# A change to a kernel

A Trainium2 kernel in Tile. Each change is traced through the code before it is run; then its result is given, and at the end why.

## The inputs

From the reference program:

~~~python
kernel_name = 'mk_decoder_postln_d1_seqx_r4_1e8efe'
~~~

The reference program's inputs, by name, type and shape:

~~~text
x: float32 [16, 112, 1024]
ctx_4096: float32 [16, 375, 1024]
L0_attn_w_gate: float32 [2752, 1024]
L0_attn_w_up: float32 [2752, 1024]
L0_attn_w_down: float32 [1024, 2752]
L0_xattn_Wq: float32 [1024, 1024]
L0_xattn_Wk: float32 [1024, 256]
L0_xattn_Wv: float32 [1024, 256]
L0_xattn_Wo: float32 [1024, 1024]
L0_ffn_qweight: int32 [1024, 128]
L0_ffn_qscale: float32 [8, 1024]
L0_ffn_qzeros: int32 [8, 1024]
~~~

## The kernel

This version passes the check below. Parts that the changes do not touch are left out, as marked.

~~~python
from collections import deque
from contextlib import ExitStack
import concourse.bass as bass
import concourse.tile as tile
from concourse import mybir
from concourse.bass import ds, ts
from concourse.masks import make_identity
from concourse._compat import with_exitstack
F32 = mybir.dt.float32
BF16 = mybir.dt.bfloat16
I32 = mybir.dt.int32
U16 = mybir.dt.uint16
AF = mybir.ActivationFunctionType
ALU = mybir.AluOpType
AX = mybir.AxisListType
PSUM = bass.MemoryType.PSUM
DRAM = bass.MemoryType.DRAM
P = 128
B, S, D = 16, 112, 1024
NT = B * S
TT = NT // P
KC = D // P
FF = 2752
TOPK = FF // 2
SK = 375
KP, NKP = 125, 3
NH, NKV, HD = 32, 8, 32
REP = NH // NKV
KVD = NKV * HD
GB = 2
GT = GB * S
NG = 8
# ... lines 33 to 42 stand in the diff
    mv = pool.tile([P, 2], F32, tag="ln_mv", name="ln_mv")
    rstd = pool.tile([P, 1], F32, tag="ln_rstd", name="ln_rstd")
    for i in range(2):
        nc.vector.bn_stats(st[:n, i, :], y[:, ts(i, D // 2)])
    nc.vector.bn_aggr(mv[:n], st[:n].rearrange("p a b -> p (a b)"))
# ... lines 48 to 292 stand in the diff
    ) as pool2:
        q = pool.tile([P, D], I32, tag="q", name="q_sb")
        zi = pool.tile([P, D], I32, tag="zi", name="zi_sb")
        sc = pool.tile([P, D], F32, tag="sc", name="sc_sb")
        zf = pool.tile([P, D], F32, tag="zf", name="zf_sb")
        nc.gpsimd.dma_start(q, qw)
        n = P // NG
        for g in range(NG):
            nc.gpsimd.dma_start(zi[ts(g, n), :], qz[g : g + 1, :].to_broadcast([n, D]))
            nc.gpsimd.dma_start(sc[ts(g, n), :], qs[g : g + 1, :].to_broadcast([n, D]))
        nc.vector.tensor_copy(zf, zi)
        for j in range(8):
            b = pool2.tile([P, D], I32, tag="b", name=f"b_{j}")
            f = pool2.tile([P, D], F32, tag="f", name=f"f_{j}")
            nc.vector.tensor_scalar(b, q, 4 * j, 15, ALU.logical_shift_right, ALU.bitwise_and)
            nc.vector.tensor_tensor(f, b, zf, ALU.subtract)
            nc.vector.tensor_tensor(w_sb[:, j, :], f, sc, ALU.mult)
def attention_and_ffn(nc, tc, ident, ident_b, negh, x1_d, k_d, v_d, wq, wo, qw, qs, qz, out):
    with ExitStack() as ctx:
        const = ctx.enter_context(tc.tile_pool(name="a_const", bufs=1))
        wq_sb = const.tile([P, KC, D], F32, tag="wq", name="wq_sb")
        wo_sb = const.tile([P, KC, D], F32, tag="wo", name="wo_sb")
        wf_sb = const.tile([P, 8, D], BF16, tag="wf", name="wf_sb")
        for i in range(4):
            nc.sync.dma_start(wq_sb[:, :, ts(i, D // 4)], wq[:, :, ts(i, D // 4)])
        unpack_weight(nc, tc, wf_sb, qw, qs, qz)
        ld = ctx.enter_context(tc.tile_pool(name="a_ld", bufs=2))
        work = ctx.enter_context(tc.tile_pool(name="a_work", bufs=2))
        small = ctx.enter_context(tc.tile_pool(name="a_small", bufs=3))
        ps_s = ctx.enter_context(tc.tile_pool(name="ps_s", bufs=2, space=PSUM))
        ps = ctx.enter_context(tc.tile_pool(name="ps", bufs=3, space=PSUM))
        ps_o = ctx.enter_context(tc.tile_pool(name="ps_o", bufs=1, space=PSUM))
        x1T, qT = {}, {}
        def q_rows(g, bb):
            if bb == 0:
                x1T[g] = work.tile([P, KC, GT], F32, tag="x1T", name=f"x1T_{g}", bufs=1)
                qT[g] = work.tile([P, KC, GT], F32, tag="qT", name=f"qT_{g}")
            xr = ld.tile([S, D], F32, tag="xr", name=f"xr_{g}_{bb}", bufs=1)
            nc.sync.dma_start(xr, x1_d[ds((g * GB + bb) * S, S), :])
            for k0 in range(0, KC, 4):
                pt = ps.tile([P, 4, S], F32, tag="ps", name=f"xrT_{g}_{bb}_{k0}")
                for k in range(4):
                    nc.tensor.transpose(pt[:, k, :], xr[:, ts(k0 + k, P)], ident[:S, :S])
                nc.scalar.copy(x1T[g][:, k0 : k0 + 4, ts(bb, S)], pt)
        def q_chunk(g, mc):
            pq = ps.tile([P, 512], F32, tag="ps", name=f"pq_{g}_{mc}")
            for kc in range(KC):
                nc.tensor.matmul(
                    pq[:, :GT], wq_sb[:, kc, ts(mc, P)], x1T[g][:, kc, :],
                    start=(kc == 0), stop=(kc == KC - 1),
                )
            nc.scalar.mul(qT[g][:, mc, :], pq[:, :GT], SCALE)
        def q_steps(g):
            return [lambda bb=bb: q_rows(g, bb) for bb in range(GB)] + [
                lambda mc=mc: q_chunk(g, mc) for mc in range(KC)
            ]
        batch = {}
        def load_batch(b):
            kt = ld.tile([P, 2, SK], F32, tag="kT", name=f"kT_{b}")
            vt = ld.tile([KP, NKP, KVD], F32, tag="v", name=f"v_{b}")
            xt = ld.tile([S, D], F32, tag="x1", name=f"x1_{b}")
            nc.sync.dma_start(kt, k_d[b])
            nc.sync.dma_start(vt, v_d[b])
            nc.sync.dma_start(xt, x1_d[ts(b, S), :])
            aT = work.tile([P, 2, REP, S], F32, tag="aT", name=f"aT_{b}")
            batch[b] = (kt, vt, xt, aT)
        def scores(b, c, r):
            kt = batch[b][0]
            q = qT[b // GB]
            pr = work.tile([S, 4, SK], F32, tag="pr", name=f"pr_{b}_{c}_{r}", bufs=3)
            nmax = small.tile([S, 4], F32, tag="nmax", name=f"nmax_{b}_{c}_{r}", bufs=4)
            sums = small.tile([S, 4], F32, tag="sums", name=f"sums_{b}_{c}_{r}", bufs=4)
            for h in range(2):
                sc = ps_s.tile([S, 2, 512], F32, tag="sc", name=f"sc_{b}_{c}_{r}_{h}")
                for k in range(2):
                    rows = ts(2 * h + k, HD)
                    nc.tensor.matmul(
                        sc[:, k, :SK], q[rows, c * REP + r, ds((b % GB) * S, S)], kt[rows, c, :],
                        start=True, stop=True,
                    )
                nc.vector.tensor_reduce(nmax[:, ts(h, 2)], sc[:, :, :SK], AX.X, ALU.max, negate=True)
                for k in range(2):
                    i = 2 * h + k
                    nc.scalar.activation(
                        pr[:, i, :], sc[:, k, :SK], AF.Exp, bias=nmax[:, i : i + 1],
                        accum_out=sums[:, i : i + 1],
                    )
            return pr, sums
        def normalize(b, c, r, pr, sums):
            nc.vector.reciprocal(sums, sums)
            nc.gpsimd.tensor_tensor(
                pr, pr, sums.unsqueeze(2).to_broadcast([S, 4, SK]), ALU.mult
# ... lines 385 to 387 left out
        def probs_t(b, c, r, pr):
            if r == 0:
                tps[b, c] = work.tile(
                    [KP, NKP, 4, REP, S], F32, tag="tp", name=f"tp_{b}_{c}"
                )
            tp = tps[b, c]
            for k in range(NKP):
                pt = ps.tile([P, 4, S], F32, tag="ps", name=f"pt_{b}_{c}_{r}_{k}")
                for i in range(4):
                    nc.tensor.transpose(pt[:KP, i, :], pr[:, i, ts(k, KP)], ident[:S, :S])
                nc.vector.tensor_copy(tp[:, k, :, r, :], pt[:KP])
        def values(b, c):
            _, vt, _, aT = batch[b]
            tp = tps.pop((b, c))
            o = ps_o.tile([P, REP, S], F32, tag="po", name=f"po_{b}_{c}")
            for k in range(NKP):
                for i in range(4):
                    nc.tensor.matmul(
                        o[ts(i, HD)], vt[:, k, ts(4 * c + i, HD)], tp[:, k, i],
                        start=(k == 0), stop=(k == NKP - 1),
                    )
            nc.scalar.copy(aT[:, c], o)
        def tail_steps(b):
            _, _, xt, aT = batch.pop(b)
            st = {}
            def project(i, h):
                if h == 0:
                    st["pp"] = ps.tile([P, 512], F32, tag="ps", name=f"pp_{b}_{i}")
                for r in range(REP):
                    nc.tensor.matmul(
                        st["pp"][:S], aT[:, h, r, :], wo_sb[:, h * REP + r, ts(i, 512)],
                        start=(h == 0 and r == 0), stop=(h == 1 and r == REP - 1),
                    )
                if h == 1:
                    nc.vector.tensor_add(xt[:, ts(i, 512)], xt[:, ts(i, 512)], st["pp"][:S])
                if h == 1 and i == 1:
                    layer_norm(nc, small, xt, xt, negh)
                    st["xb"] = work.tile([S, D], BF16, tag="xb", name=f"xb_{b}")
                    nc.vector.tensor_copy(st["xb"], xt)
            def x2_t():
                st["x2T"] = work.tile([P, 8, S], BF16, tag="x2T", name=f"x2T_{b}")
                pt = ps.tile([P, 8, S], BF16, tag="ps", name=f"px2_{b}")
                by_place = st["xb"].rearrange("t (p j) -> t j p", j=8)
                for j in range(8):
                    nc.tensor.transpose(pt[:, j, :], by_place[:, j, :], ident_b[:S, :S])
                nc.scalar.copy(st["x2T"], pt)
            def packed(i):
                pf = ps.tile([P, 512], F32, tag="ps", name=f"pf_{b}_{i}")
                for j in range(8):
                    nc.tensor.matmul(
                        pf[:S], st["x2T"][:, j, :], wf_sb[:, j, ts(i, 512)],
                        start=(j == 0), stop=(j == 7),
                    )
                yb = work.tile([S, 512], BF16, tag="yb", name=f"yb_{b}_{i}")
                nc.scalar.copy(yb, pf[:S])
                nc.vector.tensor_add(xt[:, ts(i, 512)], xt[:, ts(i, 512)], yb)
                if i == 1:
                    layer_norm(nc, small, xt, xt, negh)
                    nc.sync.dma_start(out[ts(b, S), :], xt)
            return [lambda i=i, h=h: project(i, h) for i in range(2) for h in range(2)] + [
                x2_t, lambda: packed(0), lambda: packed(1),
            ]
        units = [(b, c, r) for b in range(B) for c in range(2) for r in range(REP)]
        n_units = len(units)
        per_group = n_units // (B // GB)
        for step in q_steps(0):
            step()
        load_batch(0)
        by_head = wo.rearrange("p (c i) n -> p i c n", i=4)
        by_rep = wo_sb.rearrange("p (c r) n -> p r c n", r=REP)
        for i in range(4):
            for r in range(REP):
                nc.sync.dma_start(by_rep[ts(i, HD), r], by_head[ts(r, HD), i])
        beside, ahead = deque(), deque()
        prs = {}
        for n in range(n_units + 4):
            if 0 <= n - 1 < n_units:
                prs[n - 1] = normalize(*units[n - 1], *prs[n - 1])
            if n < n_units:
                b, c, r = units[n]
                if n % per_group == per_group // 4 and b // GB + 1 < B // GB:
                    ahead = deque(q_steps(b // GB + 1))
                if (c, r) == (1, 0) and b + 1 < B:
                    load_batch(b + 1)
                prs[n] = scores(b, c, r)
            if beside:
                beside.popleft()()
            if 0 <= n - 2 < n_units:
                probs_t(*units[n - 2], prs.pop(n - 2))
            if ahead:
                ahead.popleft()()
            if 0 <= n - 3 < n_units:
                b, c, r = units[n - 3]
                if r == REP - 1:
                    values(b, c)
                    if c == 1:
                        beside.extend(tail_steps(b))
        while beside:
            beside.popleft()()
@with_exitstack
def kernel_body(
    ctx: ExitStack,
    tc: tile.TileContext,
    x: bass.AP,
    xT: bass.AP,
    ctxT: bass.AP,
    wg: bass.AP,
    wu: bass.AP,
    wd: bass.AP,
    wq: bass.AP,
    wk: bass.AP,
    wv: bass.AP,
    wo: bass.AP,
    qw: bass.AP,
    qs: bass.AP,
    qz: bass.AP,
    out: bass.AP,
):
    nc = tc.nc
    const = ctx.enter_context(tc.tile_pool(name="const", bufs=1))
    dram = ctx.enter_context(tc.tile_pool(name="dram", bufs=1, space=DRAM))
    ident = const.tile([P, P], F32, tag="ident", name="ident")
    make_identity(nc, ident)
    ident_b = const.tile([P, P], BF16, tag="ident_b", name="ident_b")
    nc.vector.tensor_copy(ident_b, ident)
    negh = const.tile([P, 1], F32, tag="negh", name="negh")
    nc.gpsimd.memset(negh, -0.5)
    s_d = [dram.tile([P, FF], F32, tag=f"s{t}", name=f"s_d{t}") for t in range(TT)]
    m_d = [dram.tile([P, FF], BF16, tag=f"m{t}", name=f"m_d{t}") for t in range(TT)]
# ... lines 517 to 534 stand in the diff
    def rows(w):
        return w.reshape(KC, P, -1).transpose(1, 0, 2)
    i = {k: np.asarray(v) for k, v in i.items()}
    x = i["x"].reshape(NT, D)
    wq = i["L0_xattn_Wq"].reshape(D, 2, 4, REP, HD).transpose(0, 1, 3, 2, 4).reshape(D, D)
    return {
        "x": x,
        "xT": x.reshape(TT, P, KC, P).transpose(0, 3, 2, 1),
        "ctxT": i["ctx_4096"].reshape(B, SK, KC, P).transpose(0, 3, 2, 1),
        "wg": rows(i["L0_attn_w_gate"].T),
        "wu": rows(i["L0_attn_w_up"].T),
        "wd": i["L0_attn_w_down"].T,
        "wq": rows(wq),
        "wk": rows(i["L0_xattn_Wk"]),
        "wv": rows(i["L0_xattn_Wv"]),
        "wo": rows(i["L0_xattn_Wo"]),
        "qw": i["L0_ffn_qweight"].T,
        "qs": i["L0_ffn_qscale"],
        "qz": i["L0_ffn_qzeros"],
    }
def kernel(**inputs):
    import numpy as _np
    import concourse.bacc as _bacc
    import concourse.tile as _tile
    from concourse import mybir as _mybir
    from concourse.bass_utils import run_bass_kernel_spmd as _run
    nc = _bacc.Bacc("TRN2", target_bir_lowering=False, num_devices=1)
    arrays, args = {}, []
    for name, a in _lay_out(inputs).items():
        a = _np.ascontiguousarray(a)
        arrays[f"in_{name}_dram"] = a
        args.append(nc.dram_tensor(f"in_{name}_dram", a.shape, _mybir.dt.from_np(a.dtype), kind="ExternalInput").ap())
    args.append(nc.dram_tensor("out_0_dram", (NT, D), F32, kind="ExternalOutput").ap())
    with _tile.TileContext(nc) as tc:
        kernel_body(tc, *args)
    r = _run(nc, [arrays], core_ids=[0])
    return r.results[0]["out_0_dram"].reshape(B, S, D)
~~~

## The check

Each version is built for the chip and then run in the instruction-level simulator with its race detector on. The run must end, and the outputs must be finite and agree with the reference within bounds. A version can fail by a data race, a semaphore race, a deadlock, NaN or inf, wrong values, a read of memory that it has not written, or a refusal by the build. The simulator fills memory that was never written with NaN and refuses most reads of bytes that still belong to an earlier tile. Tile gives a tile its slot at its first write; tiles of one tag take their slots in the order in which the code first writes them, while other ready work may be reordered; a deadlock over slots is found when the kernel is built.

## Change 1, to the kernel above

~~~diff
--- before.py
+++ after.py
@@ -33,10 +33,10 @@
 EPS = 1e-5
 SCALE = HD ** (-0.5)
 GATE_CHUNKS = [(0, 464), (464, 464), (928, 456), (1384, 456), (1840, 456), (2296, 456)]
-PARTS = [(0, 768), (768, 768), (1536, 640), (2176, 576)]
+UP_CHUNKS = [(0, 512), (512, 512), (1024, 512), (1536, 512), (2048, 384), (2432, 320)]
+FK = -(-FF // P)
 NV = 1024
 NA = FF - NV
-KV_BESIDE = 4
 def layer_norm(nc, pool, y, out, negh):
     n = y.shape[0]
     st = pool.tile([P, 2, 6], F32, tag="ln_st", name="ln_st")
@@ -48,245 +48,277 @@
     nc.vector.tensor_scalar(rstd[:n], mv[:n, 1:2], EPS, None, ALU.add)
     nc.gpsimd.tensor_tensor(rstd[:n], rstd[:n], negh[:n], ALU.pow)
     nc.vector.tensor_scalar(out, y, mv[:n, 0:1], rstd[:n], ALU.subtract, ALU.mult)
-def gate_and_keys(nc, tc, xT, wg, ctxT, wk, wv, s_d, m_d, k_d, v_d, gates_done):
-    w_gate = ExitStack()
-    with ExitStack() as ctx:
-        const = ctx.enter_context(tc.tile_pool(name="g_const", bufs=1, side="right"))
-        ld = ctx.enter_context(tc.tile_pool(name="g_ld", bufs=2, side="right"))
-        work = ctx.enter_context(tc.tile_pool(name="g_work", bufs=2, side="right"))
-        rows = ctx.enter_context(tc.tile_pool(name="g_rows", bufs=3, side="right"))
-        small = ctx.enter_context(tc.tile_pool(name="g_small", bufs=3, side="right"))
-        ps_g = ctx.enter_context(tc.tile_pool(name="ps_g", bufs=4, space=PSUM))
-        ps_kv = ctx.enter_context(tc.tile_pool(name="ps_kv", bufs=3, space=PSUM))
-        wpool = w_gate.enter_context(tc.tile_pool(name="g_w", bufs=1, side="left"))
-        one = const.tile([P, 1], I32, tag="one", name="one")
-        nc.vector.memset(one, 1)
-        unit = const.tile([P, 1], BF16, tag="unit", name="unit")
-        nc.vector.memset(unit, 1.0)
-        wg_sb = wpool.tile([P, KC, FF], F32, tag="wg", name="wg_sb")
-        wk_sb = const.tile([P, KC, KVD], F32, tag="wk", name="wk_sb")
-        wv_sb = const.tile([P, KC, KVD], F32, tag="wv", name="wv_sb")
-        xts, acts = {}, {}
-        def load_x(t):
-            xts[t] = ld.tile([P, KC, P], F32, tag="xT", name=f"xT_{t}")
-            nc.sync.dma_start(xts[t], xT[t])
-        def gate_chunk(t, c):
-            off, w = GATE_CHUNKS[c]
-            if c == 0:
-                acts[t] = rows.tile([P, FF], F32, tag="a", name=f"a_{t}")
-                if t + 1 < TT:
-                    load_x(t + 1)
-            pg = ps_g.tile([P, 512], F32, tag="pg", name=f"pg_{t}_{c}")
+def gates_keys_up(nc, tc, ident, xT, wg, wu, wd, ctxT, wk, wv, s_d, m_d, hT_d, k_d, v_d, left):
+    io = left.enter_context(tc.tile_pool(name="g_io", bufs=2, side="left"))
+    ps_ctx, kv_ctx, search_ctx, w_ctx = ExitStack(), ExitStack(), ExitStack(), ExitStack()
+    ps_g = ps_ctx.enter_context(tc.tile_pool(name="ps_g", bufs=6, space=PSUM))
+    ps_t = ps_ctx.enter_context(tc.tile_pool(name="ps_t", bufs=2, space=PSUM))
+    kvp = kv_ctx.enter_context(tc.tile_pool(name="g_kv", bufs=1, side="left"))
+    work = search_ctx.enter_context(tc.tile_pool(name="g_work", bufs=1, side="left"))
+    rows = search_ctx.enter_context(tc.tile_pool(name="g_rows", bufs=3, side="left"))
+    small = search_ctx.enter_context(tc.tile_pool(name="g_small", bufs=3, side="left"))
+    wpool = w_ctx.enter_context(tc.tile_pool(name="g_w", bufs=1, side="right"))
+    one = work.tile([P, 1], I32, tag="one", name="one")
+    nc.vector.memset(one, 1)
+    unit = work.tile([P, 1], BF16, tag="unit", name="unit")
+    nc.vector.memset(unit, 1.0)
+    wg_sb = wpool.tile([P, KC, FF], F32, tag="wg", name="wg_sb")
+    wk_sb = kvp.tile([P, KC, KVD], F32, tag="wk", name="wk_sb")
+    wv_sb = kvp.tile([P, KC, KVD], F32, tag="wv", name="wv_sb")
+    xts, acts = {}, {}
+    def load_x(t, why):
+        xts[t] = io.tile([P, KC, P], F32, tag="xT", name=f"{why}xT_{t}")
+        nc.sync.dma_start(xts[t], xT[t])
+    def gate_chunk(t, c):
+        off, w = GATE_CHUNKS[c]
+        if c == 0 and t + 1 < TT:
+            load_x(t + 1, "g")
+        pg = ps_g.tile([P, 512], F32, tag="pg", name=f"pg_{t}_{c}")
+        for kc in range(KC):
+            nc.tensor.matmul(
+                pg[:, :w], xts[t][:, kc, :], wg_sb[:, kc, ds(off, w)],
+                start=(kc == 0), stop=(kc == KC - 1),
+            )
+        s = io.tile([P, 464], F32, tag="s", name=f"s_{t}_{c}", bufs=3)
+        nc.scalar.activation(s[:, :w], pg[:, :w], AF.Sigmoid)
+        nc.vector.tensor_mul(s[:, :w], s[:, :w], pg[:, :w])
+        nc.gpsimd.dma_start(s_d[t][:, ds(off, w)], s[:, :w])
+    ctxs = {}
+    def load_ctx(b):
+        ctxs[b] = kvp.tile([P, KC, SK], F32, tag="ctx", name=f"ctx_{b}")
+        nc.sync.dma_start(ctxs[b], ctxT[b])
+    def kv_unit(b, u):
+        if b not in ctxs:
+            load_ctx(b)
+        c = ctxs[b]
+        pk = ps_g.tile([P, 512], F32, tag="pg", name=f"pk_{b}_{u}")
+        o = kvp.tile([P, SK], F32, tag="kv", name=f"kv_{b}_{u}", bufs=3)
+        if u < 2:
+            n, w, to = P, SK, k_d[b, :, u, :]
             for kc in range(KC):
                 nc.tensor.matmul(
-                    pg[:, :w], xts[t][:, kc, :], wg_sb[:, kc, ds(off, w)],
+                    pk[:, :SK], wk_sb[:, kc, ts(u, P)], c[:, kc, :],
                     start=(kc == 0), stop=(kc == KC - 1),
                 )
-            s = work.tile([P, 464], F32, tag="s", name=f"s_{t}_{c}", bufs=3)
-            nc.scalar.activation(s[:, :w], pg[:, :w], AF.Sigmoid)
-            nc.vector.tensor_mul(s[:, :w], s[:, :w], pg[:, :w])
-            nc.scalar.activation(acts[t][:, ds(off, w)], s[:, :w], AF.Abs)
-            nc.gpsimd.dma_start(s_d[t][:, ds(off, w)], s[:, :w])
-        ctxs = {}
-        def kv_unit(b, u):
-            if u == 0:
-                ctxs[b] = ld.tile([P, KC, SK], F32, tag="ctx", name=f"ctx_{b}", bufs=1)
-                nc.sync.dma_start(ctxs[b], ctxT[b])
-            c = ctxs[b]
-            pk = ps_kv.tile([P, 512], F32, tag="pk", name=f"pk_{b}_{u}")
-            o = work.tile([P, SK], F32, tag="kv", name=f"kv_{b}_{u}", bufs=3)
-            if u < 2:
-                n, w, to = P, SK, k_d[b, :, u, :]
-                for kc in range(KC):
+        else:
+            n, w, to = KP, KVD, v_d[b, :, u - 2, :]
+            for kc in range(KC):
+                nc.tensor.matmul(
+                    pk[:KP, :KVD], c[:, kc, ts(u - 2, KP)], wv_sb[:, kc, :],
+                    start=(kc == 0), stop=(kc == KC - 1),
+                )
+        nc.scalar.copy(o[:n, :w], pk[:n, :w])
+        nc.gpsimd.dma_start(to, o[:n, :w])
+    ups = [(t, c) for t in range(TT) for c in range(len(UP_CHUNKS))]
+    sm, turned = {}, {}
+    def load_up(n):
+        if n >= len(ups):
+            return
+        t, c = ups[n]
+        off, w = UP_CHUNKS[c]
+        if c == 0:
+            load_x(t, "u")
+        s = io.tile([P, 512], F32, tag="us", name=f"us_{t}_{c}", bufs=4)
+        m = io.tile([P, 512], BF16, tag="um", name=f"um_{t}_{c}", bufs=3)
+        nc.sync.dma_start(s[:, :w], s_d[t][:, ds(off, w)])
+        nc.sync.dma_start(m[:, :w], m_d[t][:, ds(off, w)])
+        nc.gpsimd.tensor_tensor(s[:, :w], s[:, :w], m[:, :w], ALU.mult)
+        sm[t, c] = s
+    def up_chunk(n):
+        t, c = ups[n]
+        off, w = UP_CHUNKS[c]
+        if n == 0:
+            load_up(0)
+            load_up(1)
+        load_up(n + 2)
+        pu = ps_g.tile([P, 512], F32, tag="pg", name=f"pu_{t}_{c}")
+        for kc in range(KC):
+            nc.tensor.matmul(
+                pu[:, :w], xts[t][:, kc, :], wu_sb[0][:, kc, ds(off, w)],
+                start=(kc == 0), stop=(kc == KC - 1),
+            )
+        s = sm[t, c]
+        nc.vector.tensor_mul(s[:, :w], s[:, :w], pu[:, :w])
+        if n:
+            turn(n - 1)
+    def turn(n):
+        t, c = ups[n]
+        off, w = UP_CHUNKS[c]
+        h = sm.pop((t, c))
+        k0, nk = off // P, -(-w // P)
+        pt = ps_t.tile([P, 4, P], F32, tag="pt", name=f"pt_{t}_{c}")
+        hT = io.tile([P, 4, P], F32, tag="hT", name=f"hT_{t}_{c}", bufs=3)
+        for k in range(nk):
+            r = min(P, w - k * P)
+            nc.tensor.transpose(pt[:r, k, :], h[:, ds(k * P, r)], ident)
+        whole = w // P
+        nc.scalar.copy(hT[:, :whole, :], pt[:, :whole, :])
+        nc.gpsimd.dma_start(hT_d[t][:, k0 : k0 + whole, :], hT[:, :whole, :])
+        if nk > whole:
+            r = w % P
+            nc.scalar.copy(hT[:r, whole, :], pt[:r, whole, :])
+            nc.gpsimd.dma_start(hT_d[t][:r, k0 + whole, :], hT[:r, whole, :])
+    state = {}
+    def load_row(t):
+        acts[t] = rows.tile([P, FF], F32, tag="a", name=f"a_{t}")
+        nc.sync.dma_start(acts[t], s_d[t])
+    def start(t):
+        nc.scalar.activation(acts[t], acts[t], AF.Abs)
+        st = {
+            "p": small.tile([P, 1], F32, tag="p", name=f"p_{t}"),
+            "cand": small.tile([P, 1], F32, tag="cand", name=f"cand_{t}"),
+            "tmp": small.tile([P, 1], F32, tag="tmp", name=f"tmp_{t}"),
+            "nlt": small.tile([P, 1], F32, tag="nlt", name=f"nlt_{t}"),
+            "sgn": small.tile([P, 1], F32, tag="sgn", name=f"sgn_{t}"),
+        }
+        nc.vector.memset(st["p"], 0.0)
+        nc.vector.memset(st["cand"], 2.0)
+        state[t] = st
+    def count(t):
+        st, a = state[t], acts[t]
+        jv = work.tile([P, NV], BF16, tag="jv", name=f"jv_{t}")
+        ja = work.tile([P, NA], BF16, tag="ja", name=f"ja_{t}")
+        nc.scalar.activation(
+            ja, a[:, NV:], AF.Sign, bias=st["cand"], scale=-1.0, accum_out=st["sgn"]
+        )
+        nc.vector.tensor_scalar(
+            jv, a[:, :NV], st["cand"], None, ALU.is_lt, ALU.add, accum_out=st["nlt"]
+        )
+    def accept(st, n, most):
+        nc.vector.scalar_tensor_tensor(st["tmp"], n, float(most), st["cand"], ALU.is_le, ALU.mult)
+        nc.vector.tensor_max(st["p"], st["p"], st["tmp"])
+    def update(t, bit):
+        st = state[t]
+        nc.vector.scalar_tensor_tensor(st["tmp"], st["sgn"], 0.5, st["nlt"], ALU.mult, ALU.add)
+        accept(st, st["tmp"], TOPK - 1 - NA / 2)
+        if bit:
+            nc.vector.tensor_scalar(
+                st["cand"].bitcast(I32), st["p"].bitcast(I32), 1 << (bit - 1), None, ALU.bitwise_or
+            )
+        else:
+            nc.vector.tensor_tensor(
+                st["cand"].bitcast(I32), st["p"].bitcast(I32), one, ALU.add
+            )
+    def finish(t):
+        st, a = state.pop(t), acts.pop(t)
+        e = work.tile([P, FF], BF16, tag="e", name=f"e_{t}")
+        c = work.tile([P, FF], U16, tag="c", name=f"c_{t}")
+        m = work.tile([P, FF], BF16, tag="m", name=f"m_{t}")
+        nc.vector.tensor_scalar(m, a, st["cand"], None, ALU.is_lt, ALU.add, accum_out=st["nlt"])
+        accept(st, st["nlt"], TOPK - 1)
+        nc.vector.tensor_scalar(m, a, st["p"], None, ALU.is_lt, ALU.add, accum_out=st["nlt"])
+        nc.vector.tensor_scalar(st["nlt"], st["nlt"], -1.0, float(TOPK), ALU.mult, ALU.add)
+        nc.vector.tensor_scalar(e, a, st["p"], None, ALU.is_equal)
+        nc.vector.tensor_tensor_scan(c, unit.to_broadcast([P, FF]), e, 0.0, ALU.mult, ALU.add)
+        nc.vector.scalar_tensor_tensor(e, c, st["nlt"], e, ALU.is_gt, ALU.mult)
+        nc.vector.scalar_tensor_tensor(m, a, st["p"], e, ALU.is_gt, ALU.add)
+        nc.gpsimd.dma_start(m_d[t], m)
+    wu_sb = []
+    def swap():
+        w_ctx.close()
+        wpool = w_ctx.enter_context(tc.tile_pool(name="u_w", bufs=1, side="right"))
+        wu_sb.append(wpool.tile([P, KC, FF], F32, tag="wu", name="wu_sb"))
+        for off, w in UP_CHUNKS:
+            nc.sync.dma_start(wu_sb[0][:, :, ds(off, w)], wu[:, :, ds(off, w)])
+    stream = deque()
+    for t in range(TT):
+        for c in range(len(GATE_CHUNKS)):
+            stream.append((GATE_CHUNKS[c][1], lambda t=t, c=c: gate_chunk(t, c)))
+    stream.append((0, lambda: load_ctx(0)))
+    stream.append((0, swap))
+    for b in range(B):
+        for u in range(2 + NKP):
+            stream.append((SK if u < 2 else KVD, lambda b=b, u=u: kv_unit(b, u)))
+    for n, (t, c) in enumerate(ups):
+        stream.append((UP_CHUNKS[c][1] * 1.07, lambda n=n: up_chunk(n)))
+    found = set()
+    def blocked():
+        t = next((t for t in range(TT) if t not in found), None)
+        return 0 if t is None else len(UP_CHUNKS) * (TT - t) + 2
+    def emit():
+        w, what = stream.popleft()
+        what()
+        return w
+    load_x(0, "g")
+    for off, w in GATE_CHUNKS:
+        nc.sync.dma_start(wg_sb[:, :, ds(off, w)], wg[:, :, ds(off, w)])
+    nc.sync.dma_start(wk_sb, wk)
+    nc.sync.dma_start(wv_sb, wv)
+    for _ in range(2 * len(GATE_CHUNKS)):
+        emit()
+    half = 16
+    ends = len(UP_CHUNKS)
+    share = sum(w for w, _ in list(stream)[:-ends]) / (2 * half * TT)
+    load_row(0)
+    due = 0.0
+    for j in range(TT + 1):
+        new, old = (j if j < TT else None), (j - 1 if j else None)
+        if new is not None:
+            start(new)
+        for i in range(half):
+            bit_n, bit_o = 30 - i, 30 - half - i
+            if new is not None:
+                count(new)
+            if old is not None and i:
+                update(old, bit_o + 1)
+            if old is not None and bit_o >= 0:
+                count(old)
+            if new is not None:
+                update(new, bit_n)
+            due += share * ((new is not None) + (old is not None))
+            while due > 0 and len(stream) > blocked():
+                due -= emit()
+            if i == half // 2 and j + 1 < TT:
+                load_row(j + 1)
+        if old is not None:
+            finish(old)
+            found.add(old)
+    search_ctx.close()
+    kv_ctx.close()
+    down = left.enter_context(tc.tile_pool(name="d_w", bufs=1, side="left"))
+    wd_sb = down.tile([P, FK, D], F32, tag="wd", name="wd_sb")
+    full = FF // P
+    for k0 in range(0, full, 7):
+        nc.sync.dma_start(
+            wd_sb[:, k0 : k0 + 7, :],
+            wd[ds(k0 * P, 7 * P), :].rearrange("(c p) h -> p c h", p=P),
+        )
+    nc.sync.dma_start(wd_sb[: FF % P, full, :], wd[ds(full * P, FF % P), :])
+    while stream:
+        emit()
+    turn(len(ups) - 1)
+    w_ctx.close()
+    ps_ctx.close()
+    return wd_sb
+def down_and_norm(nc, tc, negh, x, hT_d, wd_sb, x1_d):
+    with ExitStack() as ctx:
+        ld = ctx.enter_context(tc.tile_pool(name="d_ld", bufs=2, side="right"))
+        small = ctx.enter_context(tc.tile_pool(name="d_small", bufs=2, side="right"))
+        ps_dn = ctx.enter_context(tc.tile_pool(name="ps_dn", bufs=4, space=PSUM))
+        loaded = {}
+        def load(t):
+            hT = ld.tile([P, FK, P], F32, tag="hT", name=f"dhT_{t}")
+            nc.sync.dma_start(hT[:, : FF // P, :], hT_d[t][:, : FF // P, :])
+            nc.sync.dma_start(hT[: FF % P, FF // P, :], hT_d[t][: FF % P, FF // P, :])
+            y = ld.tile([P, D], F32, tag="y", name=f"y_{t}", bufs=3)
+            nc.sync.dma_start(y, x[ts(t, P), :])
+            loaded[t] = hT, y
+        load(0)
+        for t in range(TT):
+            if t + 1 < TT:
+                load(t + 1)
+            hT, y = loaded.pop(t)
+            for i in range(2):
+                pd = ps_dn.tile([P, 512], F32, tag="pd", name=f"pd_{t}_{i}")
+                for k in range(FK):
+                    r = min(P, FF - k * P)
                     nc.tensor.matmul(
-                        pk[:, :SK], wk_sb[:, kc, ts(u, P)], c[:, kc, :],
-                        start=(kc == 0), stop=(kc == KC - 1),
+                        pd, hT[:r, k, :], wd_sb[:r, k, ts(i, 512)],
+                        start=(k == 0), stop=(k == FK - 1),
                     )
-            else:
-                n, w, to = KP, KVD, v_d[b, :, u - 2, :]
-                for kc in range(KC):
-                    nc.tensor.matmul(
-                        pk[:KP, :KVD], c[:, kc, ts(u - 2, KP)], wv_sb[:, kc, :],
-                        start=(kc == 0), stop=(kc == KC - 1),
-                    )
-            nc.scalar.copy(o[:n, :w], pk[:n, :w])
-            nc.gpsimd.dma_start(to, o[:n, :w])
-        state = {}
-        def start(t):
-            st = {
-                "p": small.tile([P, 1], F32, tag="p", name=f"p_{t}"),
-                "cand": small.tile([P, 1], F32, tag="cand", name=f"cand_{t}"),
-                "tmp": small.tile([P, 1], F32, tag="tmp", name=f"tmp_{t}"),
-                "nlt": small.tile([P, 1], F32, tag="nlt", name=f"nlt_{t}"),
-                "sgn": small.tile([P, 1], F32, tag="sgn", name=f"sgn_{t}"),
-            }
-            nc.vector.memset(st["p"], 0.0)
-            nc.vector.memset(st["cand"], 2.0)
-            state[t] = st
-        def count(t):
-            st, a = state[t], acts[t]
-            jv = work.tile([P, NV], BF16, tag="jv", name=f"jv_{t}", bufs=1)
-            ja = work.tile([P, NA], BF16, tag="ja", name=f"ja_{t}", bufs=1)
-            nc.scalar.activation(
-                ja, a[:, NV:], AF.Sign, bias=st["cand"], scale=-1.0, accum_out=st["sgn"]
-            )
-            nc.vector.tensor_scalar(
-                jv, a[:, :NV], st["cand"], None, ALU.is_lt, ALU.add, accum_out=st["nlt"]
-            )
-        def accept(st, n, most):
-            nc.vector.scalar_tensor_tensor(st["tmp"], n, float(most), st["cand"], ALU.is_le, ALU.mult)
-            nc.vector.tensor_max(st["p"], st["p"], st["tmp"])
-        def update(t, bit):
-            st = state[t]
-            nc.vector.scalar_tensor_tensor(st["tmp"], st["sgn"], 0.5, st["nlt"], ALU.mult, ALU.add)
-            accept(st, st["tmp"], TOPK - 1 - NA / 2)
-            if bit:
-                nc.vector.tensor_scalar(
-                    st["cand"].bitcast(I32), st["p"].bitcast(I32), 1 << (bit - 1), None, ALU.bitwise_or
-                )
-            else:
-                nc.vector.tensor_tensor(
-                    st["cand"].bitcast(I32), st["p"].bitcast(I32), one, ALU.add
-                )
-        def finish(t):
-            st, a = state.pop(t), acts.pop(t)
-            e = work.tile([P, FF], BF16, tag="e", name=f"e_{t}", bufs=1)
-            c = work.tile([P, FF], U16, tag="c", name=f"c_{t}", bufs=1)
-            m = work.tile([P, FF], BF16, tag="m", name=f"m_{t}", bufs=1)
-            nc.vector.tensor_scalar(m, a, st["cand"], None, ALU.is_lt, ALU.add, accum_out=st["nlt"])
-            accept(st, st["nlt"], TOPK - 1)
-            nc.vector.tensor_scalar(m, a, st["p"], None, ALU.is_lt, ALU.add, accum_out=st["nlt"])
-            nc.vector.tensor_scalar(st["nlt"], st["nlt"], -1.0, float(TOPK), ALU.mult, ALU.add)
-            nc.vector.tensor_scalar(e, a, st["p"], None, ALU.is_equal)
-            nc.vector.tensor_tensor_scan(c, unit.to_broadcast([P, FF]), e, 0.0, ALU.mult, ALU.add)
-            nc.vector.scalar_tensor_tensor(e, c, st["nlt"], e, ALU.is_gt, ALU.mult)
-            nc.vector.scalar_tensor_tensor(m, a, st["p"], e, ALU.is_gt, ALU.add)
-            nc.gpsimd.dma_start(m_d[t], m)
-        load_x(0)
-        for off, w in GATE_CHUNKS:
-            nc.sync.dma_start(wg_sb[:, :, ds(off, w)], wg[:, :, ds(off, w)])
-        nc.sync.dma_start(wk_sb, wk)
-        nc.sync.dma_start(wv_sb, wv)
-        for c in range(len(GATE_CHUNKS)):
-            gate_chunk(0, c)
-        kv = deque((b, u) for b in range(B) for u in range(2 + NKP))
-        half = 16
-        for j in range(TT + 1):
-            beside = deque()
-            if j + 1 < TT:
-                beside.extend(("gate", j + 1, c) for c in range(len(GATE_CHUNKS)))
-            n_kv = KV_BESIDE if j + 1 < TT else -(-len(kv) // (TT + 1 - j))
-            beside.extend(("kv", *kv.popleft()) for _ in range(n_kv))
-            new, old = (j if j < TT else None), (j - 1 if j else None)
-            if new is not None:
-                start(new)
-            n_beside = len(beside)
-            done = 0
-            for i in range(half):
-                bit_n, bit_o = 30 - i, 30 - half - i
-                if new is not None:
-                    count(new)
-                if old is not None and i:
-                    update(old, bit_o + 1)
-                if old is not None and bit_o >= 0:
-                    count(old)
-                if new is not None:
-                    update(new, bit_n)
-                while done * half < n_beside * (i + 1):
-                    kind, *what = beside.popleft()
-                    (gate_chunk if kind == "gate" else kv_unit)(*what)
-                    done += 1
-            if old is not None:
-                finish(old)
-            if j + 2 == TT:
-                w_gate.close()
-                gates_done()
-WMAX = max(w for _, w in PARTS)
-KMAX = WMAX // P
-def part_weights(nc, wp, wu, wd, q):
-    off, w = PARTS[q]
-    u = wp.tile([P, KC, WMAX], F32, tag="wu", name=f"wu_{q}")
-    d = wp.tile([P, KMAX, D], F32, tag="wd", name=f"wd_{q}")
-    nc.sync.dma_start(u[:, :, :w], wu[:, :, ds(off, w)])
-    full = w // P
-    nc.sync.dma_start(
-        d[:, :full, :], wd[ds(off, full * P), :].rearrange("(c p) h -> p c h", p=P)
-    )
-    if w % P:
-        nc.sync.dma_start(d[: w % P, full, :], wd[ds(off + full * P, w % P), :])
-    return u, d
-def up_and_down(nc, tc, ident, negh, x, xT, part, s_d, m_d, x1_d):
-    with ExitStack() as ctx:
-        acc = ctx.enter_context(tc.tile_pool(name="u_acc", bufs=1))
-        ld = ctx.enter_context(tc.tile_pool(name="u_ld", bufs=2))
-        work = ctx.enter_context(tc.tile_pool(name="u_work", bufs=2))
-        small = ctx.enter_context(tc.tile_pool(name="u_small", bufs=2))
-        ps_up = ctx.enter_context(tc.tile_pool(name="ps_up", bufs=3, space=PSUM))
-        ps_tr = ctx.enter_context(tc.tile_pool(name="ps_tr", bufs=2, space=PSUM))
-        ps_dn = ctx.enter_context(tc.tile_pool(name="ps_dn", bufs=3, space=PSUM))
-        ys = []
-        for t in range(TT):
-            ys.append(acc.tile([P, D], F32, tag=f"y{t}", name=f"y_{t}"))
-        def up(q, t, u):
-            off, w = PARTS[q]
-            xt = ld.tile([P, KC, P], F32, tag="xT", name=f"uxT_{q}_{t}", bufs=3)
-            nc.sync.dma_start(xt, xT[t])
-            s = ld.tile([P, WMAX], F32, tag="s", name=f"us_{q}_{t}", bufs=3)
-            nc.sync.dma_start(s[:, :w], s_d[t][:, ds(off, w)])
-            m = ld.tile([P, WMAX], BF16, tag="m", name=f"um_{q}_{t}", bufs=3)
-            nc.sync.dma_start(m[:, :w], m_d[t][:, ds(off, w)])
-            if q == 0:
-                nc.sync.dma_start(ys[t], x[ts(t, P), :])
-            nc.gpsimd.tensor_tensor(s[:, :w], s[:, :w], m[:, :w], ALU.mult)
-            for i in range(2):
-                pu = ps_up.tile([P, 512], F32, tag="pu", name=f"pu_{q}_{t}_{i}")
-                for kc in range(KC):
-                    nc.tensor.matmul(
-                        pu[:, : w // 2], xt[:, kc, :], u[:, kc, ts(i, w // 2)],
-                        start=(kc == 0), stop=(kc == KC - 1),
-                    )
-                nc.vector.tensor_mul(
-                    s[:, ts(i, w // 2)], s[:, ts(i, w // 2)], pu[:, : w // 2]
-                )
-            return s
-        def down(q, t, d, h):
-            w = PARTS[q][1]
-            nk = -(-w // P)
-            hT = work.tile([P, KMAX, P], F32, tag="hT", name=f"hT_{q}_{t}")
-            for k0 in range(0, nk, 4):
-                k1 = min(k0 + 4, nk)
-                pt = ps_tr.tile([P, 4, P], F32, tag="pt", name=f"upt_{q}_{t}_{k0}")
-                for k in range(k0, k1):
-                    r = min(P, w - k * P)
-                    nc.tensor.transpose(pt[:r, k - k0, :], h[:, ds(k * P, r)], ident)
-                whole = min(k1, w // P)
-                if whole > k0:
-                    nc.scalar.copy(hT[:, k0:whole, :], pt[:, : whole - k0, :])
-                if whole < k1:
-                    nc.scalar.copy(hT[: w % P, whole, :], pt[: w % P, whole - k0, :])
-            for i in range(2):
-                pd = ps_dn.tile([P, 512], F32, tag="pd", name=f"pd_{q}_{t}_{i}")
-                for k in range(nk):
-                    r = min(P, w - k * P)
-                    nc.tensor.matmul(
-                        pd, hT[:r, k, :], d[:r, k, ts(i, 512)],
-                        start=(k == 0), stop=(k == nk - 1),
-                    )
-                nc.vector.tensor_add(ys[t][:, ts(i, 512)], ys[t][:, ts(i, 512)], pd)
-            if q == len(PARTS) - 1:
-                layer_norm(nc, small, ys[t], ys[t], negh)
-                nc.gpsimd.dma_start(x1_d[ts(t, P), :], ys[t])
-        waiting = None
-        for q in range(len(PARTS)):
-            u, d = part(q)
-            for t in range(TT):
-                h = up(q, t, u)
-                if waiting:
-                    down(*waiting)
-                waiting = (q, t, d, h)
-                if t == 0 and q + 1 < len(PARTS):
-                    part(q + 1)
-        down(*waiting)
+                nc.vector.tensor_add(y[:, ts(i, 512)], y[:, ts(i, 512)], pd)
+            layer_norm(nc, small, y, y, negh)
+            nc.gpsimd.dma_start(x1_d[ts(t, P), :], y)
 def unpack_weight(nc, tc, w_sb, qw, qs, qz):
     with tc.tile_pool(name="q", bufs=1, side="right") as pool, tc.tile_pool(
         name="q2", bufs=2, side="right"
@@ -517,18 +549,12 @@
     k_d = dram.tile([B, P, 2, SK], F32, tag="k", name="k_d")
     v_d = dram.tile([B, KP, NKP, KVD], F32, tag="v", name="v_d")
     x1_d = dram.tile([NT, D], F32, tag="x1", name="x1_d")
-    with ExitStack() as weights:
-        pools, parts = [], {}
-        def part(q):
-            if not pools:
-                pools.append(weights.enter_context(tc.tile_pool(name="u_w", bufs=2, side="left")))
-            if q not in parts:
-                parts[q] = part_weights(nc, pools[0], wu, wd, q)
-            return parts[q]
-        gate_and_keys(
-            nc, tc, xT, wg, ctxT, wk, wv, s_d, m_d, k_d, v_d, lambda: (part(0), part(1))
+    hT_d = [dram.tile([P, FK, P], F32, tag=f"h{t}", name=f"hT_d{t}") for t in range(TT)]
+    with ExitStack() as left:
+        wd_sb = gates_keys_up(
+            nc, tc, ident, xT, wg, wu, wd, ctxT, wk, wv, s_d, m_d, hT_d, k_d, v_d, left
         )
-        up_and_down(nc, tc, ident, negh, x, xT, part, s_d, m_d, x1_d)
+        down_and_norm(nc, tc, negh, x, hT_d, wd_sb, x1_d)
     attention_and_ffn(nc, tc, ident, ident_b, negh, x1_d, k_d, v_d, wq, wo, qw, qs, qz, out)
 def _lay_out(i):
     import numpy as np
~~~

### Trace

1. The diff in order, no judgement yet:
   - Constants: `PARTS` and `KV_BESIDE` go; `UP_CHUNKS` and `FK` = 22 come.
   - `gates_keys_up`: new pools `g_io`, `g_kv`, `g_work`, `g_rows`, `g_small` (left) and `g_w`, then `u_w` (right); PSUM `ps_g` 6, `ps_t` 2. Rows for the search are reloaded from `s_d`; up chunks, transposes and `hT_d` stores join one `stream`.
   - Pool closes and the `wd_sb` load follow the search loop.
   - `down_and_norm` replaces `up_and_down`; it reads `hT_d` and `wd_sb` and writes `x1_d`.
   - `kernel_body` adds the DRAM tiles `hT_d` and the stack `left`.

2. SBUF space in bytes per partition, phase one.
   - `const`: 512+256+32 = 800.
   - `g_io`: xT 2×4096, s 3×1856, us 4×2048, um 3×1024, hT 3×2048 = 31168.
   - `g_kv`: 8192+8192+12000+3×1504 = 32896.
   - `g_work`: 32+32+2048+3456+3×5504 = 22080.
   - `g_rows`: 33024. `g_small`: 15×32 = 480. `g_w`: 8×2752×4 = 88064.
   - The sum is 208512. The Trainium skill's SBUF page gives 224−16 = about 208 KiB, so about 4,300 remain.

3. Phase two: 800+31168+`wd_sb` 22×4096 = 90112, plus `wu` 88064, is 210144, with about 2,700 to spare. Phase three: 800+31168+90112 plus dhT 22528, y 12288 and small 256 is 157152. All fit. PSUM is 6+2 = 8 banks, then 4 after `ps_ctx.close()`.

4. Do the pools close in stack order? Left opens io, kv, work, rows, small. `search_ctx.close()` drops small, rows, work; `kv_ctx.close()` drops kv; `d_w` then opens above io. Right holds only `g_w`, closed in `swap` before `u_w`, and that closes before `d_ld` opens. Each side is last in, first out.

5. Is `s_d[t]` complete when `load_row(t)` reads it? Twelve emits write rows 0 and 1. The remaining weights are gates 12×2752 = 33024, kv 16×1518 = 24288, ups without the last row 13×2944.6 = 38280; total 95592, share = /448 = 213.4. At j=0 i=8 row 1 is read, already emitted. At j=1 i=8, due has reached 3414+9×426.8 = 7255, past row 2's 2752. At j=2 i=8, 14083 against 5504. The gates end in j=5, ahead of every later row load. Each read is traced after its six writes, and `s_d` is a tile, so the dependencies are ordered.

6. Can an up chunk read `m_d` before `finish` writes it? `up_chunk(n)` calls `load_up(n + 2)`. With t the first row not found, emission needs len(stream) ≥ 6(14−t)+3. An up entry has n = 84−len, so n ≤ 6t−3, and the prefetch reaches 6t−1, the last chunk of row t−1. For t=0 the bound 86 excludes all ups. At t=13 chunks up to 75 go, prefetching 77, row 12. `found.add(old)` follows `finish(old)`. The +2 matches the prefetch distance exactly.

7. Are all kv units emitted before `kv_ctx.close()`? Dues total 448 shares (16+13×32+16), so 95592 is owed and kv ends at 57312. The bound of 86 would hold back only the last two units, and only while row 0 is not found; row 0 is found at j=1. What remains at the end is ups 76 to 83, using `g_io`, `ps_g`, `ps_t` and `u_w`, all open. Hence no closed tile is used.

8. `swap` frees `wg_sb` after the last gate in the stream; `wu` DMAs wait for those matmuls. Could the sync queue jam? The gates depend only on x loads and weights traced earlier. `load_ctx(0)` precedes swap, and `if b not in ctxs` avoids a second load. No cycle arises.

9. Slots by hand.
   - xT, 2 slots: `gate_chunk(t,0)` loads t+1, taking the slot of t−1, whose last chunk is traced before. For ups, n+2 = 6t loads x_t at n = 6t−2, over row t−2. `xts[0]` is replaced only at up 0, after all gates.
   - us, 4 slots: in `up_chunk(n)` n−1, n, n+1, n+2 are live; n−2 was released by `turn(n-2)` inside `up_chunk(n-1)`. Exactly enough.
   - a, 3 slots: `load_row(j+1)` beside a_j and a_{j−1}; a_{j−2} ended in the earlier `finish`.
   - ctx, 1 slot: the next load waits for units already traced.
   - `g_small`, 3 slots for two live states.
   
   Program order satisfies every slot wait.

10. Chunk shapes. `UP_CHUNKS` offsets plus widths end at 2432+320 = 2752; each start is a multiple of 128 (2432/128 = 19). First chunk: four transposes fill one `pt` bank, `whole` = 4, stored at k 0:4. Middle, w=384: three, at 16:19. Last: r = 128, 128, 64, `whole` = 2 at 19:21, then 64 partitions at k=21. Is any unwritten byte read? The load takes `[:, :21]` and `[:64, 21]`, and the k=21 matmul uses `:r` = 64 on both operands. `wd_sb` gets 3×7 chunks and rows 2688 to 2751 on 64 partitions. No gap.

11. Values. `start` applies Abs in place to the reloaded s, which equals the former `acts`. Search bits are unchanged: i=15 updates the old row with bit 0, and `finish` tests `cand`. `up_chunk` multiplies s·m by pu, with widths up to 512, one bank. Down accumulates 22 k steps with start at 0 and stop at 21, then adds x in `y`. The order of fp32 sums changes slightly only.

12. Engines. GpSimd touches SBUF only. ScalarE and VectorE read PSUM. DMAs keep the dtypes f32 to f32 and bf16 to bf16. VectorE takes one PSUM input, in the changed functions `pg`, `pu` or `pd`. The rule in the skill's PSUM page on GpSimd and DMA is met.

13. `wd_sb` lies over the search and kv regions; its DMAs wait for their releases, including the `m_d[13]` store, all traced before. The final ups' loads may queue behind them; nothing before depends on those ups. `turn(83)` precedes the close, and `hT_d` reads follow it. `y` with 3 slots: y_{t+1} reuses that of t−2, already stored.

14. Forecast: a pass. The riskiest access is the prefetched read of `m_d` by `load_up(n + 2)`, closed by `len(UP_CHUNKS) * (TT - t) + 2`. The remaining doubt is the SBUF margin of about 2,700 bytes in phase two.

Verdict before the run: it passes the check (chance of passing: 88 in 100).

### Result

The version passed the check. It also gave the right result on a Trainium2 chip.

## Why change 1 passed

A near version produced NaN or inf:

~~~text
NonfiniteError: m_d12_95 has 65536 nan elements, 100%
~~~

From that version to this one:

~~~diff
--- before.py
+++ after.py
@@ -232,4 +232,8 @@
     for n, (t, c) in enumerate(ups):
         stream.append((UP_CHUNKS[c][1] * 1.07, lambda n=n: up_chunk(n)))
+    found = set()
+    def blocked():
+        t = next((t for t in range(TT) if t not in found), None)
+        return 0 if t is None else len(UP_CHUNKS) * (TT - t) + 2
     def emit():
         w, what = stream.popleft()
@@ -263,5 +267,5 @@
                 update(new, bit_n)
             due += share * ((new is not None) + (old is not None))
-            while due > 0 and len(stream) > ends:
+            while due > 0 and len(stream) > blocked():
                 due -= emit()
             if i == half // 2 and j + 1 < TT:
@@ -269,4 +273,5 @@
         if old is not None:
             finish(old)
+            found.add(old)
     search_ctx.close()
     kv_ctx.close()
~~~

The place that could break is the prefetch. `up_chunk(n)` calls `load_up(n + 2)`, which reads `m_d`, and that row is written only by `finish`. The program is traced in order, so a read emitted before its write has no writer to depend on and takes unwritten DRAM, which the simulator fills with NaN. This rule comes from the check and from the code.

`blocked()` keeps it right. While row t is the first not found, a chunk is emitted only if n ≤ 6t−3, so the prefetch stops at 6t−1, the last chunk of row t−1. `found.add(old)` stands after `finish(old)`.

The near version held back only `ends` = 6 entries. Before `finish(12)`, 432 of the 448 shares are due, about 92178. Less 57312 for the gates and kv units, that leaves about 34866 for the ups: eleven rows (32391), then five chunks of row 11, so n reaches 70. `up_chunk(70)` loads chunk 72, which is row 12, columns 0 to 511. The message names `m_d12_95` with 65536 NaN elements, and 128 × 512 = 65536. With `blocked()`, row 12 not found holds n to 69 and the prefetch to 71.

The trace in hindsight. The forecast was right. Step 6 decided it: it derived n ≤ 6t−3 and the prefetch limit 6t−1, and placed `found.add(old)` after `finish(old)`. Steps 5 and 7 supplied the shares and the 57312 that also explain the near version. The recount gives the same 208512 and 210144 bytes, the same share of 213.4, ups 76 to 83 left over, and four live `us` slots. The pass settles the doubt in step 14 over the margin of about 2,700 bytes: the build accepted the layout. The chip run also gave the right result. No step rested on left-out lines.

To carry over. When a work queue paced by estimated cost is interleaved with the producer of its inputs, bound each emission by what has been produced, and count the prefetch distance in that bound; check it at the last rows, where the pacing runs closest to the producer.
